# A change to a kernel

A Trainium2 kernel in Tile. Each change is traced through the code before it is run; then its result is given, and at the end why.

## The kernel

This version passes the check below.

~~~python
import math
from contextlib import ExitStack
import concourse.bass as bass
import concourse.tile as tile
from concourse import mybir
from concourse.bass import ds
from concourse.masks import make_identity
from concourse._compat import with_exitstack
F32 = mybir.dt.float32
I32 = mybir.dt.int32
I16 = mybir.dt.int16
BF16 = mybir.dt.bfloat16
AF = mybir.ActivationFunctionType
OP = mybir.AluOpType
AX = mybir.AxisListType
ENG = mybir.EngineType
PSUM = bass.MemoryType.PSUM
P = 128
S = 64
V = 32
V3 = 3 * V
D = S + V3
TB = 5
BG = 25
EG = BG * TB * P
BT = 3
EB = BT * P
W = 16
Q = 4
KB = 4
SIDE = KB * BT
CT = 2 * SIDE
AHEAD = 3 * CT
NF = 4
MARGIN = 128
NO = 16
NWT = 224
NPR = 2 * S + 3 * V3
ROWS = 4 * W
CYC = [(i, (i + 1) % 3, (i + 2) % 3) for i in range(3)]
PIECE = {k: n for n, k in enumerate(
    ("w2a", "w2b", "D0", "D1", "D2", "C0", "C1", "C2", "w1a", "w1b", "B0", "B1", "B2"))}
@with_exitstack
def gnn_kernel(
    ctx: ExitStack,
    tc: tile.TileContext,
    x,
    xs_t,
    xv_t,
    attr,
    src,
    dst,
    dst_b,
    ea,
    es_t,
    lin1_ws,
    lin1_wv,
    fc_w1,
    fc_w2,
    sc_ws,
    sc_wv,
    lin2_ws,
    lin2_wv,
    out,
):
    nc = tc.nc
    N = x.shape[0]
    NT = attr.shape[1]
    NP = NT * P
    G = src.shape[0]
    GT = src.shape[2]
    TT = G * GT
    NB = -(-TT // BT)
    RATE = round(N / NB)
    assert NP >= N - 1 + W
    consts = ctx.enter_context(tc.tile_pool(name="consts", bufs=1))
    dram = ctx.enter_context(tc.tile_pool(name="dram", bufs=1, space=bass.MemoryType.DRAM))
    h_tab = dram.tile([N, D], F32, name="h_tab")
    bounds = dram.tile([1, NB], I32, name="bounds")
    of_tile = dram.tile([1, NB * BT], I32, name="of_tile")
    least = dram.tile([1, 1], I32, name="least")
    in_order = ctx.enter_context(ExitStack())
    in_order.enter_context(tc.manual_schedule(
        engines={ENG.PE, ENG.DVE, ENG.Activation, ENG.Pool, ENG.SP}))
    rel = consts.tile([P, TT], I16, name="rel")
    rows = consts.tile([1, NB], I32, name="rows")
    early = consts.tile([1, 1], F32, name="early")
    zero = consts.tile([P, 1], F32, name="zero")
    nc.vector.memset(zero, 0.0)
    ones = consts.tile([1, P], F32, name="ones")
    nc.vector.memset(ones, 1.0)
    again = consts.tile([1, 1], I32, name="again")
    redo = consts.tile([1, 1], I32, name="redo")
    loads = ctx.enter_context(tc.tile_pool(name="loads", bufs=2))
    ends = ctx.enter_context(ExitStack())
    ends_pool = ends.enter_context(tc.tile_pool(name="ends", bufs=1))
    def quads(halves):
        out = []
        for t in range(0, max(halves), 2):
            out.append([(half, u) for u in range(t, t + 2) for half in range(2) if u < halves[half]])
        return out
    chunks = [(c, (SIDE, SIDE)) for c in range(0, TT - CT + 1, CT)]
    left = len(chunks) * CT
    if left < TT:
        assert BT <= TT - left < 2 * BT
        chunks.append((left, (BT, TT - left - BT)))
    def tile_of(c, half, u):
        t0, halves = chunks[c]
        return t0 + half * halves[0] + u
    steps = []
    for c, (_, halves) in enumerate(chunks):
        for i, slots in enumerate(quads(halves)):
            steps.append((c, i, [(tile_of(c, half, u), half, u) for half, u in slots]))
    slot_of = {}
    for _, _, tiles in steps:
        for t, _, _ in tiles:
            slot_of[t] = len(slot_of)
    aheads = {}
    def ahead(t):
        a0 = t // AHEAD * AHEAD
        if a0 not in aheads:
            n = min(AHEAD, TT - a0)
            idx = loads.tile([P, AHEAD], I32, name="idx")
            eat = loads.tile([P, AHEAD, 4], F32, name="eat")
            k = 0
            while k < n:
                g, u = divmod(a0 + k, GT)
                m = min(n - k, GT - u)
                nc.sync.dma_start(idx[:, k:k + m], src[g][:, u:u + m])
                nc.sync.dma_start(eat[:, k:k + m].rearrange("p t k -> p (t k)"),
                                  ea[g].rearrange("p t k -> p (t k)")[:, 4 * u:4 * (u + m)])
                k += m
            aheads[a0] = a0, idx, eat
        return aheads[a0]
    def index(t):
        a0, idx, _ = ahead(t)
        return idx[:, t - a0:t - a0 + 1]
    def by_slots(out, of, n, f):
        m = n // CT
        for u in range(SIDE if m else 0):
            o, i = out[:, 2 * u:2 * u + 1], of[:, u:u + 1]
            f(bass.AP(tensor=o.tensor, offset=o.offset,
                      ap=[o.ap[0], [CT * o.ap[1][0], m], [o.ap[1][0], 2], *o.ap[2:]]),
              bass.AP(tensor=i.tensor, offset=i.offset,
                      ap=[i.ap[0], [CT * i.ap[1][0], m], [SIDE * i.ap[1][0], 2], *i.ap[2:]]),
              u // BT, m)
        return m * CT
    def blocks_of(j):
        c, k = divmod(j, KB)
        n = -(-chunks[c][1][0] // BT)
        return 2 * KB * c + k, 2 * KB * c + n + k
    def in_pairs(a):
        return a.rearrange("o (c k h) -> o h c k", k=KB, h=2)
    ess = {}
    def load_chunk(c, queue=nc.sync):
        if c in ess:
            return
        t0, halves = chunks[c]
        es = ess[c] = loads.tile([2 * S, SIDE * P], F32, name="es")
        for half, n in enumerate(halves):
            to = es[half * S:(half + 1) * S]
            e0 = (t0 + half * halves[0]) * P
            queue.dma_start(to[:, :n * P], es_t[:, e0:e0 + n * P])
    ident = consts.tile([P, P], F32, name="ident")
    make_identity(nc, ident)
    iota_i = consts.tile([P, W], I32, name="iota_i")
    nc.gpsimd.iota(iota_i, pattern=[[1, W]], base=0, channel_multiplier=0)
    eps = consts.tile([P, 1], F32, name="eps")
    nc.vector.memset(eps, 1e-5)
    w1 = consts.tile([2 * S, 2 * S], F32, name="w1")
    nc.vector.memset(w1, 0.0)
    w2 = consts.tile([2 * S, 2, NWT], F32, name="w2")
    nc.vector.memset(w2, 0.0)
    l2 = consts.tile([P, 11, V3], F32, name="l2")
    nc.vector.memset(l2, 0.0)
    share = ends_pool.tile([1, NB], I32, name="share")
    even = NB // (2 * KB) * 2 * KB
    nc.gpsimd.iota(share[:, :even], pattern=[[2 * KB * RATE, even // (2 * KB)], [RATE, KB], [KB * RATE, 2]],
                   base=0, channel_multiplier=0)
    nc.gpsimd.iota(share[:, even:], pattern=[[RATE, NB - even]], base=even * RATE, channel_multiplier=0)
    U = 4
    dt = ends_pool.tile([P, TT], I32, name="dt")
    lo = ends_pool.tile([P, NB], F32, name="lo")
    CH = 4 * U * P
    starts = list(range(0, N, CH))
    with tc.tile_pool(name="nodes", bufs=len(starts)) as nodes, tc.tile_pool(
        name="nodes_ps", bufs=6, space=PSUM
    ) as nps, tc.tile_pool(name="z_ps", bufs=2, space=PSUM) as zps:
        loaded = []
        def load(c0):
            cn = min(CH, N - c0)
            quarters = 4 if cn == CH else 1
            assert quarters == 4 or cn <= U * P
            xa = nodes.tile([P, CH], F32, name="xa")
            nc.sync.dma_start(xa[:S, :cn], xs_t[:, c0:c0 + cn])
            nc.sync.dma_start(xa[S:, :cn], xv_t[:2 * V, c0:c0 + cn])
            xz = nodes.tile([P, U * P], F32, name="xz")
            cq = cn // quarters
            z = xv_t[2 * V:, c0:c0 + cq]
            if quarters == 4:
                nc.sync.dma_start(xz[:, :cq], bass.AP(tensor=z.tensor, offset=z.offset,
                                                      ap=[[z.ap[0][0], V], [cq, 4], [1, cq]]))
            else:
                nc.sync.dma_start(xz[S:S + V, :cq], z)
            loaded.append((c0, cn, quarters, cq, xa, xz))
        load(starts[0])
        at = consts.tile([P, NT], F32, name="at")
        nc.scalar.dma_start(at, attr)
        l1 = consts.tile([P, P], F32, name="l1")
        nc.vector.memset(l1, 0.0)
        nc.scalar.dma_start(l1[:S, :S], lin1_ws)
        for i in range(2):
            r = slice(S + i * V, S + (i + 1) * V)
            nc.scalar.dma_start(l1[r, r], lin1_wv)
        scales = [(l1[:S], 1.0 / math.sqrt(S)), (l1[S:], 1.0 / math.sqrt(V))]
        def scale():
            for m, by in scales:
                nc.vector.tensor_scalar_mul(m, m, by)
            scales.clear()
        def block_diagonal(name, w, n, scale, queue=nc.scalar):
            k = w.shape[0]
            m = consts.tile([n * k, n * k], F32, name=name)
            nc.vector.memset(m, 0.0)
            for i in range(n):
                queue.dma_start(m[i * k:(i + 1) * k, i * k:(i + 1) * k], w)
            if scale != 1.0:
                scales.append((m, scale))
            return m
        l1z = consts.tile([P, P], F32, name="l1z")
        nc.vector.memset(l1z, 0.0)
        for q in range(4):
            nc.scalar.dma_start(l1z[q:q + 4 * V - 3:4, q * V:(q + 1) * V], lin1_wv)
        scales.append((l1z, 1.0 / math.sqrt(V)))
        for m, by in scales:
            nc.scalar.mul(m, m, by)
        scales.clear()
        nc.scalar.dma_start(dt[0:1], dst[0:1])
        for c0 in starts[1:]:
            load(c0)
        index(0)
        raw = ends_pool.tile([2 * S, NWT], F32, name="raw")
        for half in range(2):
            r = slice(half * S, (half + 1) * S)
            nc.sync.dma_start(w1[r, r], fc_w1)
            nc.sync.dma_start(raw[r], fc_w2)
        def bases():
            firsts = dt[0:1, 0:(even - 1) * BT + 1:BT].rearrange("o (c h k) -> o h c k", k=KB, h=2)
            for half in range(2):
                nc.vector.tensor_copy(in_pairs(rows[:, :even])[:, half], firsts[:, half])
            nc.vector.tensor_copy(rows[:, even:], dt[0:1, even * BT:(NB - 1) * BT + 1:BT])
            base_f = ends_pool.tile([1, NB], F32, name="base_f")
            nc.vector.tensor_copy(base_f, rows)
            for b0 in range(0, NB, U * P):
                b1 = min(NB, b0 + U * P)
                ps = nps.tile([P, U, P], F32, name="hp").rearrange("p u c -> p (u c)")
                nc.tensor.matmul(ps[:, :b1 - b0], ones, base_f[:, b0:b1], start=True, stop=True)
                nc.scalar.copy(lo[:, b0:b1], ps[:, :b1 - b0])
            nc.vector.tensor_sub(share, rows, share)
            nc.vector.tensor_reduce(early, share, AX.X, OP.min)
            nc.vector.tensor_scalar(early, early, -float(MARGIN), None, op0=OP.is_lt)
        for c0, cn, quarters, cq, xa, xz in loaded:
            if c0 == 3 * CH:
                bases()
            ht = nodes.tile([P, 4 * U, D], F32, name="ht", bufs=3)
            nt = -(-cn // P)
            first = c0 // P
            full = cn // P
            for t0 in range(0, nt, U):
                ps = nps.tile([P, U, P], F32, name="hp")
                for t in range(t0, min(t0 + U, nt)):
                    n = min(P, cn - t * P)
                    nc.tensor.matmul(ps[:n, t - t0], xa[:, t * P:t * P + n], l1,
                                     start=True, stop=True)
                k = min(U, full - t0)
                nc.vector.tensor_mul(
                    ht[:, t0:t0 + k, :P], ps[:, :k],
                    at[:, first + t0:first + t0 + k, None].to_broadcast([P, k, P]))
                if t0 + k < nt <= t0 + U:
                    n = cn - full * P
                    nc.vector.tensor_scalar(ht[:n, full, :P], ps[:n, full - t0],
                                            at[:n, first + full:first + full + 1], None, op0=OP.mult)
            pz = zps.tile([P, U, 4, V], F32, name="pz")
            r = slice(0, P) if quarters == 4 else slice(S, S + V)
            by = l1z if quarters == 4 else l1[r, r]
            for u in range(-(-cq // P)):
                n = min(P, cq - u * P)
                nc.tensor.matmul(pz[:n, u, :quarters].rearrange("p q c -> p (q c)"),
                                 xz[r, u * P:u * P + n], by, start=True, stop=True)
            if quarters == 4:
                nc.vector.tensor_mul(
                    ht[:, :, P:].rearrange("p (q u) c -> p u q c", q=4), pz,
                    at[:, first:first + 4 * U].rearrange("p (q u) -> p u q", q=4)[:, :, :, None]
                    .to_broadcast([P, U, 4, V]))
            else:
                nc.vector.tensor_mul(ht[:, :full, P:], pz[:, :full, 0],
                                     at[:, first:first + full, None].to_broadcast([P, full, V]))
            if cn > full * P:
                n = cn - full * P
                nc.vector.tensor_scalar(ht[:n, full, P:], pz[:n, full, 0],
                                        at[:n, first + full:first + full + 1], None, op0=OP.mult)
            nc.gpsimd.dma_start(
                h_tab[c0:c0 + full * P, :].rearrange("(q p) d -> p q d", p=P), ht[:, :full])
            if cn > full * P:
                nc.sync.dma_start(h_tab[c0 + full * P:c0 + cn, :], ht[:n, full])
    load_chunk(0, nc.gpsimd)
    nc.gpsimd.dma_start(dt, dst)
    iota = consts.tile([P, W], F32, name="iota")
    nc.vector.tensor_copy(iota, iota_i)
    for half in range(2):
        r = slice(half * S, (half + 1) * S)
        at_c = 0
        for a, b in ((64, 128), (0, 64), (192, 224), (160, 192), (128, 160)):
            nc.vector.tensor_scalar_mul(w2[r, half, at_c:at_c + b - a], raw[r, a:b], 1.0 / math.sqrt(64))
            at_c += b - a
    scs = consts.tile([S, V3], F32, name="scs")
    nc.sync.dma_start(scs, sc_ws)
    scv = block_diagonal("scv", sc_wv, 3, 1.0 / math.sqrt(V), nc.sync)
    al_s = 0.25 / math.sqrt(96)
    al_v = 0.25 / math.sqrt(128)
    maps = [("s", 0, ("w1a", "w1b"), lin2_ws, 0, 0, al_s)]
    maps += [("v", 0, (f"B{i}",), lin2_wv, S, i * V, al_v) for i in range(3)]
    for i, j, l in CYC:
        maps += [("s", 1 + i, (f"C{i}",), lin2_ws, S, 0, al_s / math.sqrt(3)),
                 ("v", 1 + i, ("w2a", "w2b"), lin2_wv, 0, i * V, al_v),
                 ("v", 1 + i, (f"D{j}",), lin2_wv, S + V, l * V, -al_v / math.sqrt(2)),
                 ("v", 1 + i, (f"D{l}",), lin2_wv, S + V, j * V, al_v / math.sqrt(2))]
    terms = {}
    for to, part, pieces, w, r0, c0, by in maps:
        for k, piece in enumerate(pieces):
            four, at_p = divmod(PIECE[piece], 4)
            if four == 3:
                at_p = 3 - (len(PIECE) - 1) % 4 + at_p
            m = terms.setdefault((to, part, four), len(terms))
            at_r = at_p * V
            r = l2[at_r:at_r + V, m, c0:c0 + w.shape[1]]
            nc.sync.dma_start(r, w[r0 + k * V:r0 + (k + 1) * V])
            scales.append((r, by))
    assert len(terms) == 11
    scales.append((scs, 1.0 / math.sqrt(S)))
    def relative(out, of, b0, m):
        l = lo[:, 2 * b0:2 * b0 + 1]
        nc.vector.tensor_tensor(
            out, of, bass.AP(tensor=l.tensor, offset=l.offset,
                             ap=[l.ap[0], [2 * KB * l.ap[1][0], m], [l.ap[1][0], 2]]), op=OP.subtract)
    for t in range(by_slots(rel, dt, TT, relative), TT):
        nc.vector.tensor_tensor(rel[:, slot_of[t]:slot_of[t] + 1], dt[:, t:t + 1],
                                lo[:, t // BT:t // BT + 1], op=OP.subtract)
    scale()
    ends.close()
    in_order.close()
    sums = ctx.enter_context(tc.tile_pool(name="sums", bufs=1))
    acc = sums.tile([V3, 2, NP], F32, name="acc")
    ZP = 16
    assert NP % ZP == 0
    def clear(k):
        c = slice(k * (NP // ZP), (k + 1) * (NP // ZP))
        nc.scalar.copy(acc[:, :, c], zero[:V3, :, None].to_broadcast([V3, 2, NP // ZP]))
    def hidden(pool, psum, es, halves, t0, n):
        ph = psum.tile([2 * S, Q * P], F32, name="ph", tag="misc")
        hid = pool.tile([2 * S, Q * P], F32, name="hid")
        ends = [max(0, min(n, m - t0)) for m in halves]
        assert ends[0] >= ends[1]
        for k, c0, c1 in ((2 * S, 0, ends[1]), (S, ends[1], ends[0])):
            if c1 > c0:
                c = slice(c0 * P, c1 * P)
                nc.tensor.matmul(ph[:k, c], w1[:k, :k], es[:k, t0 * P + c0 * P:t0 * P + c1 * P],
                                 start=True, stop=True)
                nc.scalar.activation(hid[:k, c], ph[:k, c], AF.Silu, scale=1.0 / math.sqrt(64))
        return hid
    def gather(pool, idx):
        hg = pool.tile([P, Q, D], F32, name="hg")
        for t, i in enumerate(idx):
            nc.gpsimd.indirect_dma_start(
                out=hg[:, t, :], out_offset=None, in_=h_tab,
                in_offset=bass.IndirectOffsetOnAxis(ap=i, axis=0))
        return hg
    def weights(psum, hid, slots):
        pw = psum.tile([P, Q, 256], F32, name="pw")
        n = len(slots)
        for t in range(0, n, 2):
            half, c = slots[t]
            m = min(2, n - t)
            assert half == 0 and all(slots[t + k] == (k, c) for k in range(m))
            nc.tensor.matmul(pw[:, t:t + m, :NWT], hid[:m * S, c * P:(c + 1) * P], w2[:m * S, :m],
                             start=True, stop=True)
        return pw
    def products(pool, pw, hg, n, between=None):
        pr = pool.tile([P, Q, NPR], F32, name="pr", bufs=3)
        full = pr[:, :n, PIECE["w2a"] * V:]
        two = bass.AP(tensor=full.tensor, offset=full.offset,
                      ap=[full.ap[0], full.ap[1], [(PIECE["w1a"] - PIECE["w2a"]) * V, 2], [1, S]])
        nc.vector.tensor_mul(
            two,
            pw[:, :n, :2 * S].rearrange("p t (k c) -> p t k c", k=2),
            hg[:, :n, None, :S].to_broadcast([P, n, 2, S]))
        if between:
            between.pop(0)()
        for k, first in enumerate(("D0", "C0", "B0")):
            first = PIECE[first] * V
            nc.vector.tensor_mul(
                pr[:, :n, first:first + V3].rearrange("p t (i c) -> p t i c", i=3),
                pw[:, :n, None, 2 * S + k * V:2 * S + (k + 1) * V].to_broadcast([P, n, 3, V]),
                hg[:, :n, S:].rearrange("p t (i c) -> p t i c", i=3))
            if between:
                between.pop(0)()
        return pr
    def select(pool, r, e):
        oh = pool.tile([P, W], F32, name="oh")
        nc.vector.tensor_tensor(oh, r.to_broadcast([P, W]), iota, op=OP.is_equal)
        sel = pool.tile([P, 1, 4, W], F32, name="sel1")
        nc.vector.tensor_mul(sel, oh[:, None, None, :].to_broadcast([P, 1, 4, W]),
                             e[:, None, :, None].to_broadcast([P, 1, 4, W]))
        return sel
    sorted_eat = {}
    def by_slot(t):
        a0, _, eat = ahead(t)
        if a0 not in sorted_eat:
            n = min(AHEAD, TT - a0)
            eas = loads.tile([P, AHEAD, 4], F32, name="eas")
            m = n // CT
            for u in range(0, SIDE if m else 0, 2):
                o, i = eas[:, 2 * u:2 * u + 1], eat[:, u:u + 1]
                nc.scalar.copy(
                    bass.AP(tensor=o.tensor, offset=o.offset,
                            ap=[o.ap[0], [4 * CT, m], [8, 2], [4, 2], [1, 4]]),
                    bass.AP(tensor=i.tensor, offset=i.offset,
                            ap=[i.ap[0], [4 * CT, m], [4, 2], [4 * SIDE, 2], [1, 4]]))
            m *= CT
            for k in range(m, n):
                o = slot_of[a0 + k] - a0
                nc.scalar.copy(eas[:, o], eat[:, k])
            sorted_eat[a0] = eas
        return sorted_eat[a0]
    def select_quad(pool, tiles):
        n = len(tiles)
        t0 = slot_of[tiles[0][0]]
        u = t0 % AHEAD
        oh = pool.tile([P, Q, W], F32, name="oh4")[:, :n]
        nc.vector.tensor_tensor(oh, rel[:, t0:t0 + n, None].to_broadcast([P, n, W]),
                                iota[:, None, :].to_broadcast([P, n, W]), op=OP.is_equal)
        sel = pool.tile([P, Q, 4, W], F32, name="sel", bufs=3)
        nc.vector.tensor_mul(
            sel[:, :n], oh[:, :, None, :].to_broadcast([P, n, 4, W]),
            by_slot(tiles[0][0])[:, u:u + n, :, None].to_broadcast([P, n, 4, W]))
        return sel
    def add_tile(pa, half, sel, t, pr, start, stop):
        nc.tensor.matmul(pa[half * ROWS:(half + 1) * ROWS, :NPR],
                         sel[:, t].rearrange("p k w -> p (k w)"), pr, start=start, stop=stop)
    def turned(psum, sa, tt, b, n):
        pt = psum.tile([P, 512], F32, name="pt", tag="misc")
        k = n * ROWS
        for four in range(4):
            c = min(four * P, NPR - P)
            nc.tensor.transpose(pt[:, four * P:four * P + k], sa[:k, c:c + P], ident[:k, :k])
        by = pt.rearrange("c (f b k n) -> c f k b n", f=4, b=2, k=4)
        nc.scalar.copy(tt[:, :6, b:b + n].rearrange("c (f k) b n -> c f k b n", f=2),
                       by[:, :2, 1:, :n])
        nc.scalar.copy(tt[:, 6:, b:b + n], by[:, 2:, 0, :n])
    def second(pool, psum, tt, nb):
        po = psum.tile([V3, 2, NO, W], F32, name="po", tag="misc")
        for k, to in enumerate("sv"):
            of = [key for key in terms if key[0] == to]
            for n, (_, part, four) in enumerate(of):
                assert part and four < 2 or not part and four >= 2
                r = slice(P - V if four == 3 else 0, P)
                a = tt[r, four * 3 + part - 1 if part else 4 + four]
                nc.tensor.matmul(po[:, k, :nb], l2[r, terms[to, part, four]], a[:, :nb],
                                 start=(n == 0), stop=(n == len(of) - 1))
        os = pool.tile([V3, 2, NO, W], F32, name="os", bufs=1)
        nc.scalar.copy(os[:, :, :nb], po[:, :, :nb])
        return os
    def add(base, os, b):
        window = acc[:, :, ds(base, W)]
        nc.vector.tensor_add(window, window, os[:, :, b])
    def finish(fin, psum, t0, nt, p, most=NF):
        whole = nt if p == P else nt - 1
        xt = fin.tile([P, most, D], F32, name="xt", bufs=2)
        held = []
        if whole < nt:
            nc.vector.memset(xt[:, whole], 0.0)
        parts = [(slice(t0 * P, (t0 + whole) * P), slice(0, whole), P)] if whole else []
        if whole < nt:
            parts.append((slice((t0 + whole) * P, (t0 + whole) * P + p), slice(whole, nt), p))
        for nodes_of, k, n in parts:
            nc.sync.dma_start(xt[:n, k], x[nodes_of, :].rearrange("(t p) d -> p t d", p=n))
        def turn(k):
            if not held:
                held.extend(fin.tile([P, most, *shape], F32, name=name) for name, shape in (
                    ("z", [2 * V3]), ("sg", [V3]), ("y", [D]), ("st", [6]), ("mv", [2]),
                    ("rs", [])))
            z = held[0]
            c = (t0 + k) * P
            pp = psum.tile([P, 2, V3], F32, name="pp", tag="misc")
            for m in range(2):
                nc.tensor.transpose(pp[:, m], acc[:, m, c:c + P], ident[:V3, :V3])
            return lambda: nc.vector.tensor_scalar(
                z[:, k], pp.rearrange("p m c -> p (m c)"), at[:, t0 + k:t0 + k + 1], None,
                op0=OP.mult)
        def gates():
            z, sg = held[:2]
            nc.scalar.activation(sg[:, :nt], z[:, :nt, :V3], AF.Sigmoid)
        def gated():
            z, sg, y = held[:3]
            nc.vector.tensor_mul(y[:, :nt, :S], z[:, :nt, :S], sg[:, :nt, :S])
            nc.vector.tensor_mul(
                y[:, :nt, S:].rearrange("p t (c i) -> p t i c", i=3),
                z[:, :nt, V3:].rearrange("p t (i c) -> p t i c", i=3),
                sg[:, :nt, None, S:].to_broadcast([P, nt, 3, V]))
        def residual():
            y = held[2]
            nc.vector.tensor_add(y[:, :nt], y[:, :nt], xt[:, :nt])
        def moments():
            _, _, y, st, mv, _ = held
            for k in range(nt):
                nc.vector.bn_stats(st[:, k], y[:, k])
            for k in range(nt):
                nc.vector.bn_aggr(mv[:, k], st[:, k])
        def root():
            mv, rs = held[4:]
            nc.scalar.activation(rs[:, :nt], mv[:, :nt, 1], AF.Sqrt, bias=eps)
        def norm():
            _, _, y, _, mv, rs = held
            nc.vector.reciprocal(rs[:, :nt], rs[:, :nt])
            for k in range(nt):
                nc.vector.tensor_scalar(y[:, k], y[:, k], mv[:, k, 0:1], rs[:, k:k + 1],
                                        op0=OP.subtract, op1=OP.mult)
            for nodes_of, k, n in parts:
                nc.sync.dma_start(out[nodes_of, :].rearrange("(t p) d -> p t d", p=n), y[:n, k])
        return [lambda k=k: turn(k) for k in range(nt)] + [
            gates, gated, residual, moments, root, norm]
    tiles_of_nodes = -(-N // P)
    LAST = NF
    jobs = [(t, min(NF, tiles_of_nodes - LAST - t), P)
            for t in range(0, tiles_of_nodes - LAST, NF)]
    last_job = (tiles_of_nodes - LAST, LAST, N - (tiles_of_nodes - 1) * P)
    with tc.tile_pool(
        name="fin", bufs=1
    ) as fin, tc.tile_pool(
        name="late", bufs=2
    ) as late, tc.tile_pool(name="edge", bufs=2) as edge, tc.tile_pool(
        name="deep", bufs=4
    ) as deep, tc.tile_pool(name="pw_ps", bufs=2, space=PSUM) as pw_ps, tc.tile_pool(
        name="pa_ps", bufs=2, space=PSUM
    ) as pa_ps, tc.tile_pool(name="misc_ps", bufs=2, space=PSUM) as misc_ps:
        hids = {}
        def farthest(pool):
            far = pool.tile([P, 2], F32, name="far", bufs=1)
            def of(k, op):
                nc.vector.tensor_reduce(far[:, k:k + 1], rel, AX.X, op)
            def both():
                nc.vector.tensor_scalar(far[:, 0:1], far[:, 0:1], -float(W - 1), None, op0=OP.add)
                nc.vector.tensor_scalar(far[:, 1:2], far[:, 1:2], -1.0, None, op0=OP.mult)
                nc.vector.tensor_tensor(far[:, 0:1], far[:, 0:1], far[:, 1:2], op=OP.max)
                pf = misc_ps.tile([1, P], F32, name="pf", tag="misc")
                nc.tensor.transpose(pf, far[:, 0:1], ident)
                out = pool.tile([1, 1], F32, name="out_of", bufs=1)
                nc.vector.tensor_reduce(out, pf, AX.X, OP.max)
                nc.vector.tensor_scalar(again, out, 0.0, float(G), op0=OP.is_gt, op1=OP.mult)
                nc.vector.tensor_scalar(out, out, 0.0, None, op0=OP.is_gt)
                nc.vector.tensor_tensor(redo, early, out, op=OP.max)
            return {20: lambda: of(0, OP.max), 22: lambda: of(1, OP.min), 24: both}
        def fetch(n):
            if n < len(steps):
                c, i, tiles = steps[n]
                if i == 0:
                    load_chunk(c)
                for t, _, _ in tiles:
                    ahead(t)
        def hide(n):
            if n >= len(steps):
                return
            c, i, _ = steps[n]
            if i % 2:
                return
            load_chunk(c)
            hids[c, i // 2] = hidden(edge, misc_ps, ess[c], chunks[c][1], 2 * i, 4)
        CHN = 500
        def self_connection(c0):
            cn = min(CHN, N - c0)
            xs = loads.tile([S, CHN], F32, name="xs2", bufs=1)
            nc.sync.dma_start(xs[:, :cn], xs_t[:, c0:c0 + cn])
            xv = loads.tile([V3, CHN], F32, name="xv2", bufs=1)
            nc.sync.dma_start(xv[:, :cn], xv_t[:, c0:c0 + cn])
            def part(k, w, t):
                p = misc_ps.tile([V3, CHN], F32, name="psc", tag="misc")
                nc.tensor.matmul(p[:, :cn], w, t[:, :cn], start=True, stop=True)
                return lambda: nc.vector.tensor_add(acc[:, k, c0:c0 + cn], acc[:, k, c0:c0 + cn],
                                                    p[:, :cn])
            return [lambda: part(0, scs, xs), lambda: part(1, scv, xv)]
        pas = {}
        tts = {}
        turns = []
        maps_due, turns_due, adds = [], [], []
        def due(queue, n):
            out = []
            while queue and queue[0][0] <= n:
                out.append(queue.pop(0)[1:])
            return out
        def close(j, n):
            sa = late.tile([P, NPR], F32, name="sa")
            nc.scalar.copy(sa, pas.pop(j)[:, :NPR])
            turns_due.append((n + 2, j, sa))
        def turn_blocks(n, j, sa):
            if not turns:
                tts[0] = late.tile([P, 8, NO, W], F32, name="tt", bufs=1)
            turned(misc_ps, sa, tts[0], len(turns), 2)
            turns.extend((2 * j, 2 * j + 1))
            if len(turns) == NO or NB - 2 * j - 2 in (28, 18, 8, 2, 0):
                done = list(turns)
                turns.clear()
                maps_due.append((n + 1, done))
        def output(n, blocks):
            while adds:
                for a in add_up(adds[0][0]):
                    add(*a)
            os = second(late, misc_ps, tts[0], len(blocks))
            at_base = {}
            run = sorted(blocks)
            while run:
                m = 1
                while m < len(run) and run[m] == run[0] + m:
                    m += 1
                _, values = nc.values_load_multi_w_load_instructions(
                    rows[0:1, run[0]:run[0] + m], engines=[ENG.DVE], min_val=0, max_val=N - 1,
                    skip_runtime_bounds_check_because="every entry of dst is the index of a node")
                at_base.update(zip(run[:m], values))
                run = run[m:]
            adds.extend((n + 2, b, os, k, at_base[b]) for k, b in enumerate(blocks))
        assert NB % 2 == 0
        ended = set()
        def sum_up(n, tiles, pr, sel):
            for slot, (t, half, u) in sorted(enumerate(tiles), key=lambda k: (k[1][2], k[1][1])):
                k, m = divmod(u, BT)
                j = t // CT * KB + k
                b = blocks_of(j)[half]
                assert b == t // BT
                if j not in pas and m == 0:
                    pas[j] = pa_ps.tile([P, 512], F32, name="pa")
                stop = m == BT - 1 or t == TT - 1
                add_tile(pas[j], half, sel, slot, pr[:, slot], start=(m == 0), stop=stop)
                if stop:
                    ended.add(b)
                    if set(blocks_of(j)) <= ended:
                        close(j, n)
        def add_up(n):
            if not adds or adds[0][0] > n:
                return []
            _, b, os, k, base = adds.pop(0)
            waiting.discard(blocks_of(b // 2)[b % 2])
            return [(base, os, k)]
        waiting = set(range(NB))
        to_do = list(jobs)
        turning, doing = [], []
        def begin():
            if to_do and not turning and not doing:
                t, nt, p = to_do[0]
                end = (t + nt - 1) * P + p
                if not waiting or min(waiting) * RATE >= end + MARGIN:
                    job = finish(fin, misc_ps, *to_do.pop(0))
                    turning.extend(job[:nt])
                    doing.extend(job[nt:])
        with tc.manual_schedule(engines={ENG.PE, ENG.DVE, ENG.Activation, ENG.Pool}):
            fetch(0)
            hide(0)
            waits = []
            pieces = list(range(0, N, CHN))
            products_due = []
            checks = farthest(late)
            for n, (c, i, tiles) in enumerate(steps):
                if 2 <= n < 2 + ZP // 2:
                    for k in range(2):
                        clear(2 * (n - 2) + k)
                if n in checks:
                    checks[n]()
                fetch(n + 4)
                hg = gather(deep, [index(t) for t, _, _ in tiles])
                pw = weights(pw_ps, hids[c, i // 2], [(half, u - i // 2 * 4) for _, half, u in tiles])
                rest = turning.pop(0)() if turning else None
                step_on = not rest and doing.pop(0) if doing and not turning and not rest else None
                ready = []
                def first(n=n):
                    if rest:
                        rest()
                    ready.extend(add_up(n))
                pr = products(edge, pw, hg, len(tiles), [first, lambda n=n: ready.extend(add_up(n))])
                sel = select_quad(edge, tiles)
                for a in ready:
                    add(*a)
                if step_on:
                    step_on()
                begin()
                waits.append((tiles, pr, sel))
                if len(waits) > 2:
                    sum_up(n, *waits.pop(0))
                hide(n + 2)
                for blocks, in due(maps_due, n):
                    output(n, blocks)
                for j, sa in due(turns_due, n):
                    turn_blocks(n, j, sa)
                if products_due:
                    products_due.pop(0)()()
                if n % 30 == 13 and pieces:
                    products_due.extend([lambda: (lambda: None)] * 3 + self_connection(pieces.pop(0)))
            assert not pieces and not products_due
            last_steps = finish(fin, misc_ps, *last_job, most=LAST)
            n = len(steps)
            while waits:
                sum_up(n, *waits.pop(0))
            while turns_due or maps_due:
                n += 1
                for blocks, in due(maps_due, n):
                    output(n, blocks)
                for j, sa in due(turns_due, n):
                    turn_blocks(n, j, sa)
            assert len(adds) <= NO
            n += 2
            while adds:
                for a in add_up(n) + add_up(n):
                    add(*a)
            while turning or doing or to_do:
                begin()
                for f in turning:
                    f()()
                for f in doing:
                    f()
                turning.clear()
                doing.clear()
            for f in last_steps[:LAST]:
                f()()
            for f in last_steps[LAST:]:
                f()
        n_redo = nc.values_load(redo[0:1, 0:1], min_val=0, max_val=1)
        with tc.For_i(0, n_redo, 1):
            n_again = nc.values_load(again[0:1, 0:1], min_val=0, max_val=G)
            for half in range(2):
                nc.sync.dma_start(
                    bounds[:, :even].rearrange("o (c h k) -> o h c k", k=KB, h=2)[:, half],
                    in_pairs(rows[:, :even])[:, half])
            nc.sync.dma_start(bounds[:, even:], rows[:, even:])
            for t in range(BT):
                nc.sync.dma_start(of_tile[0].rearrange("(b t) -> b t", t=BT)[:, t:t + 1],
                                  bounds[0, :, None])
            with tc.For_i(0, n_again, 1) as g, tc.For_i(0, GT, 1) as k:
                t = g * GT + k
                idx = loads.tile([P, 1], I32, name="idx1", bufs=1)
                nc.sync.dma_start(idx, src[ds(g, 1), :, ds(k, 1)].rearrange("o p t -> p (o t)"))
                eat = loads.tile([P, 4], F32, name="eat1", bufs=1)
                nc.sync.dma_start(eat, ea[ds(g, 1), :, ds(k, 1)].rearrange("o p t k -> p (o t k)"))
                base0 = loads.tile([P, 1], I32, name="base1", bufs=1)
                nc.sync.dma_start(base0, of_tile[0:1, ds(t, 1)].to_broadcast([P, 1]))
                to = loads.tile([P, 1], I32, name="to1", bufs=1)
                nc.sync.dma_start(to, dst[:, ds(t, 1)])
                line = loads.tile([1, P], I32, name="line1", bufs=1)
                with nc.allow_non_contiguous_dma(reason="one tile's destinations"):
                    nc.sync.dma_start(line, dst[:, ds(t, 1)].rearrange("p o -> o p"))
                ends = loads.tile([1, 2], I32, name="ends1", bufs=1)
                for k, op in enumerate((OP.min, OP.max)):
                    nc.vector.tensor_reduce(ends[:, k:k + 1], line, AX.X, op)
                nc.sync.dma_start(least, ends[:, 0:1])
                low = loads.tile([P, 1], I32, name="low1", bufs=1)
                nc.sync.dma_start(low, least.to_broadcast([P, 1]))
                es = loads.tile([2 * S, SIDE * P], F32, name="es")
                nc.sync.dma_start(es[:S, :P], es_t[:, ds(t * P, P)])
                hid = hidden(edge, misc_ps, es, (1, 0), 0, 1)
                hg = gather(deep, [idx])
                pr = products(edge, weights(pw_ps, hid, [(0, 0)]), hg, 1)
                r = edge.tile([P, 1], F32, name="r", bufs=1)
                had = edge.tile([P, 2], F32, name="had", bufs=1)
                nc.vector.tensor_tensor(r, to, base0, op=OP.subtract)
                nc.vector.tensor_scalar(had[:, 0:1], r, 0.0, None, op0=OP.is_ge)
                nc.vector.tensor_scalar(had[:, 1:2], r, float(W), float(2 * NP), op0=OP.is_lt,
                                        op1=OP.mult)
                nc.vector.tensor_mul(had[:, 0:1], had[:, 0:1], had[:, 1:2])
                nc.vector.tensor_tensor(r, to, low, op=OP.subtract)
                nc.vector.tensor_add(r, r, had[:, 0:1])
                first = nc.values_load(ends[0:1, 0:1], min_val=0, max_val=N - 1)
                last = nc.values_load(ends[0:1, 1:2], min_val=0, max_val=N - 1)
                with tc.For_i(first, last + 1, W) as base:
                    base = nc.s_assert_within(
                        base, 0, N - 1, skip_runtime_bounds_check_because="it is at most `last`")
                    pa = pa_ps.tile([P, 512], F32, name="pa")
                    sel = select(late, r, eat)
                    add_tile(pa, 0, sel, 0, pr[:, 0], start=True, stop=True)
                    sa = late.tile([P, NPR], F32, name="sa")
                    nc.scalar.copy(sa[:ROWS], pa[:ROWS, :NPR])
                    tt = late.tile([P, 8, NO, W], F32, name="tt", bufs=1)
                    turned(misc_ps, sa, tt, 0, 1)
                    add(base, second(late, misc_ps, tt, 1), 0)
                    nc.vector.tensor_scalar_add(r, r, -float(W))
            for pool, job, most in [(fin, job, NF) for job in jobs] + [(fin, last_job, LAST)]:
                job_steps = finish(pool, misc_ps, *job, most=most)
                for f in job_steps[:job[1]]:
                    f()()
                for f in job_steps[job[1]:]:
                    f()
_WEIGHTS = ["lin1_ws", "lin1_wv", "fc_w1", "fc_w2", "sc_ws", "sc_wv", "lin2_ws", "lin2_wv"]
def kernel(**inputs):
    import numpy as _np
    import concourse.bacc as _bacc
    import concourse.tile as _tile
    from concourse import mybir as _mybir
    from concourse.bass_utils import run_bass_kernel_spmd as _run
    def given(name):
        return _np.asarray(inputs[name])
    x, src, dst = given("x"), given("src"), given("dst")
    n, e = x.shape[0], src.shape[0]
    nt = -(-(n - 1 + W) // P)
    attr = _np.zeros(nt * P, x.dtype)
    attr[:n] = given("node_vec1")[:, 0]
    tiles = BG * TB
    laid = {
        "x": x,
        "xs_t": x[:, :S].T,
        "xv_t": x[:, S:].reshape(n, V, 3).transpose(2, 1, 0).reshape(V3, n),
        "attr": attr.reshape(nt, P).T,
        "src": src.reshape(-1, tiles, P).transpose(0, 2, 1),
        "dst": dst.reshape(-1, P).T,
        "dst_b": dst.reshape(-1, EG),
        "ea": given("edge_attr_4").reshape(-1, tiles, P, 4).transpose(0, 2, 1, 3),
        "es_t": given("edge_attr_64").T,
        **{k: given(f"L0_gnn_{k}") for k in _WEIGHTS},
    }
    nc = _bacc.Bacc("TRN2", target_bir_lowering=False, num_devices=1)
    arrays, args = {}, []
    for name, a in laid.items():
        a = _np.ascontiguousarray(a)
        arrays[f"in_{name}_dram"] = a
        args.append(nc.dram_tensor(f"in_{name}_dram", a.shape, _mybir.dt.from_np(a.dtype),
                                   kind="ExternalInput").ap())
    args.append(nc.dram_tensor("out_0_dram", x.shape, F32, kind="ExternalOutput").ap())
    with _tile.TileContext(nc) as tc:
        gnn_kernel(tc, *args)
    r = _run(nc, [arrays], core_ids=[0])
    return r.results[0]["out_0_dram"]
~~~

## The check

Each version is built for the chip and then run in the instruction-level simulator with its race detector on. The run must end, and the outputs must be finite and agree with the reference within bounds. A version can fail by a data race, a semaphore race, a deadlock, NaN or inf, wrong values, a read of memory that it has not written, or a refusal by the build. The simulator fills memory that was never written with NaN and refuses most reads of bytes that still belong to an earlier tile. Tile gives a tile its slot at its first write; tiles of one tag take their slots in the order in which the code first writes them, while other ready work may be reordered; a deadlock over slots is found when the kernel is built. The race detector takes semaphore waits and drains, with what follows from them, as order. Queue order serves between TensorE's matmuls and transposes, except in the row-tile case below; on another engine it does not order a compute instruction's write after an earlier compute instruction's read, whatever the distance. It also counts as data races, when nothing orders them, two engines on one PSUM bank and 32-partition quadrant, reads included; two matmuls from different row tiles of one tiling mode into one bank and quadrant; and two Pool instructions in which different Q7 cores both read or both write the same 16 partitions, the cores being counted from each operand's start partition. A wait on an engine's compute instruction covers its earlier compute instructions. Most reads of SBUF or PSUM bytes last written under another tensor's name are refused, padding included.

## Change 1, to the kernel above

~~~diff
--- before.py
+++ after.py
@@ -151,8 +151,12 @@
         return 2 * KB * c + k, 2 * KB * c + n + k
     def in_pairs(a):
         return a.rearrange("o (c k h) -> o h c k", k=KB, h=2)
+    def behind(ins, mark):
+        if mark is not None:
+            tc.add_manual_dep(ins.ins, mark.ins.name, mybir.DependencyInfo(
+                mybir.DependencyClass.Sync, mybir.DependencyReason.DATA), reason="order")
     ess = {}
-    def load_chunk(c, queue=nc.sync):
+    def load_chunk(c, queue=nc.sync, mark=None):
         if c in ess:
             return
         t0, halves = chunks[c]
@@ -160,7 +164,9 @@
         for half, n in enumerate(halves):
             to = es[half * S:(half + 1) * S]
             e0 = (t0 + half * halves[0]) * P
-            queue.dma_start(to[:, :n * P], es_t[:, e0:e0 + n * P])
+            ins = queue.dma_start(to[:, :n * P], es_t[:, e0:e0 + n * P])
+            if half == 0:
+                behind(ins, mark)
     ident = consts.tile([P, P], F32, name="ident")
     make_identity(nc, ident)
     iota_i = consts.tile([P, W], I32, name="iota_i")
@@ -355,7 +361,7 @@
     def clear(k):
         c = slice(k * (NP // ZP), (k + 1) * (NP // ZP))
         nc.scalar.copy(acc[:, :, c], zero[:V3, :, None].to_broadcast([V3, 2, NP // ZP]))
-    def hidden(pool, psum, es, halves, t0, n):
+    def hidden(pool, psum, es, halves, t0, n, later=None):
         ph = psum.tile([2 * S, Q * P], F32, name="ph", tag="misc")
         hid = pool.tile([2 * S, Q * P], F32, name="hid")
         ends = [max(0, min(n, m - t0)) for m in halves]
@@ -365,7 +371,13 @@
                 c = slice(c0 * P, c1 * P)
                 nc.tensor.matmul(ph[:k, c], w1[:k, :k], es[:k, t0 * P + c0 * P:t0 * P + c1 * P],
                                  start=True, stop=True)
-                nc.scalar.activation(hid[:k, c], ph[:k, c], AF.Silu, scale=1.0 / math.sqrt(64))
+                def activate(k=k, c=c):
+                    return nc.scalar.activation(hid[:k, c], ph[:k, c], AF.Silu,
+                                                scale=1.0 / math.sqrt(64))
+                if later is None:
+                    activate()
+                else:
+                    later.append(activate)
         return hid
     def gather(pool, idx):
         hg = pool.tile([P, Q, D], F32, name="hg")
@@ -381,9 +393,9 @@
             half, c = slots[t]
             m = min(2, n - t)
             assert half == 0 and all(slots[t + k] == (k, c) for k in range(m))
-            nc.tensor.matmul(pw[:, t:t + m, :NWT], hid[:m * S, c * P:(c + 1) * P], w2[:m * S, :m],
-                             start=True, stop=True)
-        return pw
+            last = nc.tensor.matmul(pw[:, t:t + m, :NWT], hid[:m * S, c * P:(c + 1) * P],
+                                    w2[:m * S, :m], start=True, stop=True)
+        return pw, last
     def products(pool, pw, hg, n, between=None):
         pr = pool.tile([P, Q, NPR], F32, name="pr", bufs=3)
         full = pr[:, :n, PIECE["w2a"] * V:]
@@ -446,16 +458,21 @@
     def add_tile(pa, half, sel, t, pr, start, stop):
         nc.tensor.matmul(pa[half * ROWS:(half + 1) * ROWS, :NPR],
                          sel[:, t].rearrange("p k w -> p (k w)"), pr, start=start, stop=stop)
-    def turned(psum, sa, tt, b, n):
+    def turned(psum, sa, tt, b, n, later=None):
         pt = psum.tile([P, 512], F32, name="pt", tag="misc")
         k = n * ROWS
         for four in range(4):
             c = min(four * P, NPR - P)
             nc.tensor.transpose(pt[:, four * P:four * P + k], sa[:k, c:c + P], ident[:k, :k])
         by = pt.rearrange("c (f b k n) -> c f k b n", f=4, b=2, k=4)
-        nc.scalar.copy(tt[:, :6, b:b + n].rearrange("c (f k) b n -> c f k b n", f=2),
-                       by[:, :2, 1:, :n])
-        nc.scalar.copy(tt[:, 6:, b:b + n], by[:, 2:, 0, :n])
+        copies = [lambda: nc.scalar.copy(tt[:, :6, b:b + n].rearrange("c (f k) b n -> c f k b n", f=2),
+                                         by[:, :2, 1:, :n]),
+                  lambda: nc.scalar.copy(tt[:, 6:, b:b + n], by[:, 2:, 0, :n])]
+        if later is None:
+            for f in copies:
+                f()
+        else:
+            later.extend(copies)
     def second(pool, psum, tt, nb):
         po = psum.tile([V3, 2, NO, W], F32, name="po", tag="misc")
         for k, to in enumerate("sv"):
@@ -563,7 +580,7 @@
             if n < len(steps):
                 c, i, tiles = steps[n]
                 if i == 0:
-                    load_chunk(c)
+                    load_chunk(c, mark=marks[0])
                 for t, _, _ in tiles:
                     ahead(t)
         def hide(n):
@@ -572,8 +589,8 @@
             c, i, _ = steps[n]
             if i % 2:
                 return
-            load_chunk(c)
-            hids[c, i // 2] = hidden(edge, misc_ps, ess[c], chunks[c][1], 2 * i, 4)
+            load_chunk(c, mark=marks[0])
+            hids[c, i // 2] = hidden(edge, misc_ps, ess[c], chunks[c][1], 2 * i, 4, later)
         CHN = 500
         def self_connection(c0):
             cn = min(CHN, N - c0)
@@ -587,6 +604,16 @@
                 return lambda: nc.vector.tensor_add(acc[:, k, c0:c0 + cn], acc[:, k, c0:c0 + cn],
                                                     p[:, :cn])
             return [lambda: part(0, scs, xs), lambda: part(1, scv, xv)]
+        later, closed = [], []
+        marks = [None]
+        def catch_up():
+            fs = later + closed
+            later.clear()
+            closed.clear()
+            for k, f in enumerate(fs):
+                ins = f()
+                if k == 0:
+                    behind(ins, marks[0])
         pas = {}
         tts = {}
         turns = []
@@ -598,12 +625,13 @@
             return out
         def close(j, n):
             sa = late.tile([P, NPR], F32, name="sa")
-            nc.scalar.copy(sa, pas.pop(j)[:, :NPR])
+            pa = pas.pop(j)
+            closed.append(lambda: nc.scalar.copy(sa, pa[:, :NPR]))
             turns_due.append((n + 2, j, sa))
         def turn_blocks(n, j, sa):
             if not turns:
                 tts[0] = late.tile([P, 8, NO, W], F32, name="tt", bufs=1)
-            turned(misc_ps, sa, tts[0], len(turns), 2)
+            turned(misc_ps, sa, tts[0], len(turns), 2, later)
             turns.extend((2 * j, 2 * j + 1))
             if len(turns) == NO or NB - 2 * j - 2 in (28, 18, 8, 2, 0):
                 done = list(turns)
@@ -662,6 +690,8 @@
         with tc.manual_schedule(engines={ENG.PE, ENG.DVE, ENG.Activation, ENG.Pool}):
             fetch(0)
             hide(0)
+            catch_up()
+            hide(2)
             waits = []
             pieces = list(range(0, N, CHN))
             products_due = []
@@ -674,15 +704,12 @@
                     checks[n]()
                 fetch(n + 4)
                 hg = gather(deep, [index(t) for t, _, _ in tiles])
-                pw = weights(pw_ps, hids[c, i // 2], [(half, u - i // 2 * 4) for _, half, u in tiles])
-                rest = turning.pop(0)() if turning else None
-                step_on = not rest and doing.pop(0) if doing and not turning and not rest else None
+                pw, marks[0] = weights(pw_ps, hids[c, i // 2], [(half, u - i // 2 * 4) for _, half, u in tiles])
+                catch_up()
+                free = n % 2 == 0 or n + 3 >= len(steps)
+                step_on = doing.pop(0) if doing and not turning else None
                 ready = []
-                def first(n=n):
-                    if rest:
-                        rest()
-                    ready.extend(add_up(n))
-                pr = products(edge, pw, hg, len(tiles), [first, lambda n=n: ready.extend(add_up(n))])
+                pr = products(edge, pw, hg, len(tiles), [lambda n=n: ready.extend(add_up(n))] * 2)
                 sel = select_quad(edge, tiles)
                 for a in ready:
                     add(*a)
@@ -692,26 +719,32 @@
                 waits.append((tiles, pr, sel))
                 if len(waits) > 2:
                     sum_up(n, *waits.pop(0))
-                hide(n + 2)
+                if free and turning:
+                    turning.pop(0)()()
+                elif free and products_due:
+                    products_due.pop(0)()()
                 for blocks, in due(maps_due, n):
                     output(n, blocks)
                 for j, sa in due(turns_due, n):
                     turn_blocks(n, j, sa)
-                if products_due:
-                    products_due.pop(0)()()
+                hide(n + 3)
                 if n % 30 == 13 and pieces:
-                    products_due.extend([lambda: (lambda: None)] * 3 + self_connection(pieces.pop(0)))
+                    products_due.extend(self_connection(pieces.pop(0)))
+            catch_up()
             assert not pieces and not products_due
             last_steps = finish(fin, misc_ps, *last_job, most=LAST)
             n = len(steps)
             while waits:
                 sum_up(n, *waits.pop(0))
+                marks[0] = None
+                catch_up()
             while turns_due or maps_due:
                 n += 1
                 for blocks, in due(maps_due, n):
                     output(n, blocks)
                 for j, sa in due(turns_due, n):
                     turn_blocks(n, j, sa)
+                catch_up()
             assert len(adds) <= NO
             n += 2
             while adds:
@@ -763,7 +796,7 @@
                 nc.sync.dma_start(es[:S, :P], es_t[:, ds(t * P, P)])
                 hid = hidden(edge, misc_ps, es, (1, 0), 0, 1)
                 hg = gather(deep, [idx])
-                pr = products(edge, weights(pw_ps, hid, [(0, 0)]), hg, 1)
+                pr = products(edge, weights(pw_ps, hid, [(0, 0)])[0], hg, 1)
                 r = edge.tile([P, 1], F32, name="r", bufs=1)
                 had = edge.tile([P, 2], F32, name="had", bufs=1)
                 nc.vector.tensor_tensor(r, to, base0, op=OP.subtract)
~~~

### Trace

1. The diff, in its order.
 - `behind` adds a Sync dependency from a given instruction on `mark`. `load_chunk` gains `mark`, used on the half-0 DMA into `es`.
 - `hidden` gains `later`: the Silu reading `ph` (PSUM tag `misc`) and writing `hid` can be deferred.
 - `weights` also returns its last matmul into `pw`.
 - `turned` gains `later`: the two ScalarE copies from `pt` (tag `misc`) into `tt` can be deferred.
 - `fetch` and `hide` pass `marks[0]`; `hide` passes `later`.
 - New `later`, `closed`, `marks` and `catch_up`, which emits the deferred ScalarE work and ties its first instruction to `marks[0]`.
 - `close` defers the copy `pa` to `sa`.
 - The prologue adds `catch_up()` and `hide(2)`.
 - In the loop, `catch_up` follows `weights`; `turning` and `products_due` move after `sum_up`; `hide(n + 3)` comes last.
 - The tail gains `catch_up` calls, and the redo loop takes `[0]` of `weights`.

2. `behind` and the names. `later`, `closed` and `marks` are assigned in the pool block before `fetch(0)` calls the closures, so they exist. In the prologue `marks[0]` is None and `behind` does nothing. In the loop `pw, marks[0] = weights(...)` runs before `catch_up()`, so the first deferred instruction of step n waits on the last `pw` matmul of step n itself.

3. The `es` DMA. `fetch(n + 4)` sits before `weights`, so its mark is the `pw` matmul of step n-1. That matmul does not depend on a chunk still to be loaded: chunk 1 starts at step 6, is fetched at step 2, and is read by `hide(6)` at step 3. No cycle here.

4. `hid` (edge, 2 slots). Each full chunk has `quads((12, 12))`, 6 steps, so i = n % 6. `hide(n + 3)` acts for odd n. The prologue makes hid 0 and the `ph` of hid 2; step 0's `catch_up` writes hid 2. At step 1 `hide(4)` fills a `ph`; hid 4 is first written in step 2's `catch_up`, after steps 0 and 1 have read hid 0. Step 2 reads hid 2, step 4 reads hid 4. Every write precedes its read, and two slots are enough.

5. `pa` (2 slots) and `sa`. `len(waits) > 2` first holds at n=2, so step n sums step n-2. A block ends at u = 2, 5, 8, 11, that is at summed i = 1, 2, 4, 5, so closes fall at n % 6 = 3, 4, 0, 1. At n=3 `pa` of j=0 ends at u=2 and j=1 starts at u=3: two tiles live. Step 4's `catch_up` copies j=0 out before j=2 starts at n=5 (u=6). Turning is due at close + 2, after the `sa` copy of close + 1. These hold.

6. `tt`. A turn at step n puts its copies in `later`; step n+1's `catch_up` emits them, and `output` is due at n+1, after that call. The read follows the write in the traced code.

7. The `misc` tag, two PSUM slots (`misc_ps`, bufs=2), shared by `ph`, `pt`, `pp`, `po`, `psc`, `pf`. In a step after `catch_up`: `pp` or `psc` is read at once by VectorE; `po` is copied at once by `second`; then `pt` and `ph` stay unread until the next step's `catch_up`. Turns fall at n % 6 = 5, 0, 2, 3 and hides at odd n, so at n % 6 = 3 and 5 both slots end the step with deferred readers. Question: does anything write a `misc` tile between the end of such a step and the next `weights`/`catch_up`?

8. An ordinary step, such as 6 after 5: `clear` is ScalarE on `acc`, `fetch` is DMA, `gather` is Pool, then `pw` in its own pool. None takes `misc`. `pw` needs only its own slot and an older `hid`. `catch_up` then drains both. Closed for ordinary steps.

9. The other code before `weights` is `if n in checks: checks[n]()`. Entries 20 and 22 are VectorE reductions of `rel` into `far`. Entry 24 is `both`, with `pf = misc_ps.tile([1, P], F32, name="pf", tag="misc")` and `nc.tensor.transpose(pf, far[:, 0:1], ident)`. It writes a `misc` tile at the start of step 24.

10. State at the end of step 23. 23 % 6 = 5. Step 21 summed step 19 (i=1, u=2,3), where u=2 has m=2 for both halves, so `close(j, 21)` ran and `turns_due` got 23. Step 23 therefore calls `turned(..., later)`: `pt` is written by TensorE and its copies deferred. Then `hide(26)`: 26 % 6 = 2 is even, so `ph` is written by TensorE and its Silu deferred. Both slots are held. `later` is [copy pt, copy pt, Silu, ...].

11. Step 24 in code order on TensorE: the transpose into `pf`, then the `pw` matmuls of step 24. TensorE is under `tc.manual_schedule`, so that order stands. `pf` needs the release of `pt` or `ph`, which depends on all accessors. The first copy of `pt` is fs[0] and carries `behind(ins, marks[0])` with the mark at step 24's last `pw` matmul. The Silu on `ph` follows that copy on ScalarE, also manually ordered. Cycle: `pf` waits for a slot, the slot for the ScalarE copy, the copy for `pw` of step 24, and `pw` sits behind `pf`.

12. Could a shorter loop avoid it? One group has BG * TB = 125 tiles: five full chunks of six steps already give 30 steps. Step 24 exists for any G ≥ 1, and chunk 3 (steps 18 to 23) and chunk 4 (24 to 29) are full. A third PSUM slot is not there: `pw` takes 2 banks twice, `pa` 2 and `misc` 2, all eight banks of 2 KiB that the Trainium skill's PSUM page gives. Nor does the mark resolve to an earlier matmul, since it is reassigned just before `catch_up`.

13. Remaining places. The tail sets `marks[0] = None` and catches up after each `sum_up`; each later pass has at most the `pt` tiles due before the next `catch_up`. The redo loop passes no `later`, so its copies are immediate. Whether `pieces` drains by the assert depends on N, which is not printed.

14. Weighing. The values and data orders look kept. The slot cycle at step 24 depends on no timing: two `misc` slots are held by deferred readers whose first waits for a matmul queued behind the third tile's writer. The forecast is a deadlock over slots, found when the kernel is built.

Verdict before the run: it deadlocks (chance of passing: 4 in 100).

### Result

The version deadlocked.

~~~text
DeadlockException: Deadlock detected!
Tile xt_5897 (needed by I-5898, InstDMACopy from kernel.py::502) is waiting for a slot of tag 'xt' (without tag= or offset=, a tile's tag is its name) of pool 'fin' (bufs=2); all of that tag's slots are held by xt_3023, xt_4293.
Tile idx_2661 (needed by I-2663, InstDMACopy from kernel.py::129) is waiting for a slot of tag 'idx' (without tag= or offset=, a tile's tag is its name) of pool 'loads' (bufs=2); all of that tag's slots are held by idx_1043, idx_1877.
Tile xs2_3769 (needed by I-3770, InstDMACopy from kernel.py::598) is waiting for a slot of tag 'xs2' (without tag= or offset=, a tile's tag is its name) of pool 'loads' (bufs=1); all of that tag's slots are held by xs2_2407.
Tile xv2_3771 (needed by I-3772, InstDMACopy from kernel.py::600) is waiting for a slot of tag 'xv2' (without tag= or offset=, a tile's tag is its name) of pool 'loads' (bufs=1); all of that tag's slots are held by xv2_2409.
Tile eat_3506 (needed by I-3508, InstDMACopy from kernel.py::130) is waiting for a slot of tag 'eat' (without tag= or offset=, a tile's tag is its name) of pool 'loads' (bufs=2); all of that tag's slots are held by eat_1878, eat_2662.
Tile pf_1507 (needed by I-1508, InstMatmult from kernel.py::572) is waiting for a slot of tag 'misc' of pool 'misc_ps' (bufs=2); all of that tag's slots are held by ph_1501, pt_1496.
Tile hg_1674 (needed by I-1677, InstDMACopy from kernel.py::385) is waiting for a slot of tag 'hg' (without tag= or offset=, a tile's tag is its name) of pool 'deep' (bufs=4); all of that tag's slots are held by hg_1514, hg_1555, hg_1596, hg_1633.
If the tiles on a line above must be live at the same time, raise bufs= for their tag or give some of them another tag.
  line 864, in kernel: with _tile.TileContext(nc) as tc:
~~~

## Trying a fix

Steps 9 to 11 found it: `pf_1507` (I-1508, the transpose in `both`) waits on `misc`, whose two slots are held by `ph_1501` and `pt_1496`, both awaiting step 24's `catch_up`. The check must run after that call, which frees both; an immediate VectorE reader then frees `pf`.

~~~diff
--- before.py
+++ after.py
@@ -701,10 +701,10 @@
                     for k in range(2):
                         clear(2 * (n - 2) + k)
-                if n in checks:
-                    checks[n]()
                 fetch(n + 4)
                 hg = gather(deep, [index(t) for t, _, _ in tiles])
                 pw, marks[0] = weights(pw_ps, hids[c, i // 2], [(half, u - i // 2 * 4) for _, half, u in tiles])
                 catch_up()
+                if n in checks:
+                    checks[n]()
                 free = n % 2 == 0 or n + 3 >= len(steps)
                 step_on = doing.pop(0) if doing and not turning else None
~~~

The `pf` transpose now follows step 24's `pw` matmuls, so the marked copies can run and release `pt` and `ph` first. VectorE reads `pf` before `products`, leaving two slots for that step's later tiles. The tail holds at most two deferred `pt` tiles per pass, which fits. The remaining risk is a fault hidden behind this deadlock, such as a later slot cycle or a race among the deferred copies; it looks small. Chance of passing: 88 in 100.

The patched version passed the check.

The run confirms that moving `checks[n]()` below `catch_up()` removes the slot cycle, and no other fault showed; it did not run on a chip. The patch cures the fault for the check and keeps every deferral and mark of the change. Only `pf` loses its place ahead of step 24's `pw` matmuls. The reductions of steps 20 and 22 move too, but keep their place among VectorE's instructions.

## Why change 1 failed

Two rules decide: a slot frees only after every access to its tile, and `manual_schedule` keeps each engine listed in `engines=` in code order. Before the change, `hidden` and `turned` emitted their ScalarE readers at once, ahead of the check, and with no mark on a later matmul. Both `misc` slots could therefore be freed without anything queued behind `pf`.

On a chip. The build stops while the instructions are being ordered, so no program exists and nothing reaches a chip.

The trace in hindsight. The forecast was right, and steps 9 to 11 decided it. Recounted: 21 % 6 = 3 is a close, the turn falls at 23, and 26 % 6 = 2 makes `hide` act. One group of 125 tiles gives five full chunks, 30 steps, before the remainder, so step 24 always exists.

Step 13 left open whether `pieces` drains, since N is not printed. The failure was raised on leaving `TileContext`, after all code was traced, so that assert held. The pass of the patched version supports steps 3 to 8, which found no slot cycle in ordinary steps, and step 13 on the tail.

To carry over. When the readers of tiles in a shared tag are deferred to a later point and tied to a later instruction, list every first write of that tag between the deferral and that point, one-off branches such as `if n in checks` included. Count them against the tag's slots, and check whether the tied instruction is queued behind one of them or otherwise depends on it.
